# Moving one chunk of one-hot columns per half from the vector engine to the scalar engine, and re-dividing the work of splitting the table

A Trainium2 kernel in raw Bass, reviewed for correctness before it was run.

## The reference

~~~python
import numpy as np
import jax
import jax.numpy as jnp
def _softmax(x, axis=-1):
    return jax.nn.softmax(x, axis=axis)
def _gelu(x):
    return jax.nn.gelu(x, approximate=True)
def _silu(x):
    return jax.nn.silu(x)
def _sigmoid(x):
    return jax.nn.sigmoid(x)
def _layernorm(x, axis=-1, eps=1e-05):
    m = jnp.mean(x, axis=axis, keepdims=True)
    v = jnp.var(x, axis=axis, keepdims=True)
    return (x - m) / jnp.sqrt(v + eps)
def _scatter_add(tgt, idx, src, axis=0):
    return tgt.at[idx].add(src)
def _segment_sum(src, seg, n):
    return jax.ops.segment_sum(src, seg, n)
kernel_name = 'mk_rec_standalone_d1_rec_r8_12985b'
def setup_inputs(seed: int=0):
    np.random.seed(seed)
    _w = jnp.asarray
    def _rec_inputs():
        import jax
        import jax.numpy as jnp
        _rk = jax.random.key(seed)
        r_ids = jax.random.randint(jax.random.fold_in(_rk, 1), (512, 32, 20), 0, 12500, jnp.int32)
        r_lengths = jax.random.randint(jax.random.fold_in(_rk, 2), (512, 32), 0, 21, jnp.int32)
        return (r_ids, r_lengths)
    r_ids, r_lengths = _rec_inputs()
    def _L0_rec_setup():
        import jax, jax.numpy as jnp
        import numpy as np
        B, F, V, L, E = (512, 32, 12500, 20, 64)
        key = jax.random.key(seed)
        k1, k2, k3 = jax.random.split(key, 3)
        ids = jax.random.randint(k1, (B, F, L), 0, V, dtype=jnp.int64)
        lengths = jax.random.randint(k2, (B, F), 0, L + 1, dtype=jnp.int64)
        tables = jax.random.normal(k3, (F, V, E), dtype=jnp.float32) * 0.02
        return {'ids': ids, 'lengths': lengths, 'tables': tables}
    _L0_rec_all = _L0_rec_setup()
    _L0_rec_in = {k: v for k, v in _L0_rec_all.items() if k in ('tables',)}
    del _L0_rec_all
    return {'r_ids': r_ids, 'r_lengths': r_lengths, 'L0_rec_tables': _L0_rec_in['tables']}
def reference(r_ids, r_lengths, L0_rec_tables):
    import jax
    import jax.numpy as jnp
    def _L0_rec_ref(ids, lengths, tables):
        import jax, jax.numpy as jnp
        import numpy as np
        B, F, V, L, E = (512, 32, 12500, 20, 64)
        F_, V_, E_ = tables.shape
        Bq, _, L_ = ids.shape
        flat = tables.reshape(F_ * V_, E_)
        offs = jnp.arange(F_, dtype=ids.dtype)[None, :, None] * V_
        emb = flat[ids + offs]
        mask = (jnp.arange(L_) < lengths[..., None]).astype(emb.dtype)
        pooled = jnp.einsum('bfle,bfl->bfe', emb, mask)
        out = pooled.reshape(Bq, F_ * E_)
        return jnp.nan_to_num(out)
    y = _L0_rec_ref(r_ids, r_lengths, L0_rec_tables)
    return y
_drawn_inputs = setup_inputs
def setup_inputs(seed=0):
    import zlib
    import numpy as np
    out = dict(_drawn_inputs(seed))
    spreads = {}
    factors = {}
    for name, (base, spread) in spreads.items():
        noise = np.random.default_rng([zlib.crc32(name.encode()), seed]).standard_normal(out[name].shape)
        drawn = base * np.exp(spread * noise) if base else spread * noise
        out[name] = jnp.asarray(drawn.astype(out[name].dtype))
    for name, factor in factors.items():
        out[name] = (out[name] * factor).astype(out[name].dtype)
    return out
~~~

## The kernel before

This version passed the check below.

Parts that the change does not touch are left out, as marked.

~~~python
from contextlib import ExitStack
import concourse.bass as bass
from concourse import mybir
P = 128
M = 19
TRIO = 3
GROUP = 2 * TRIO
SETS = 2
PARTS = 3
CHUNKS = 7
PER_CHUNK = 6
PAIRS = PER_CHUNK // 2
AHEAD = 2
BUFFERS = 8
SLOTS = BUFFERS // 2
PUT_AT = 2
def turn(l):
    return l % 2
PARTED_AT = {0: 9, 2: 16, 5: 28}
HIGH_AT = {0: 7, 1: 12, 2: 19, 3: 22, 4: 24, 5: 25, 6: 34}
PARTED_BY_VECTOR = {5: 1, 7: 3, 9: 4, 11: 6}
MIDDLE_AT = {1: 14, 3: 20, 4: 26, 6: 32}
FIRST_GATHER = 45
PAIR_OF_TILES = 27
PER_BODY = 109
def add_stage(t):
    return 41 + 13 * t // 3
def since(l):
    return 6 * l // 5
READ_FIRST, READ_SECOND, CLEAN = 1, CHUNKS + 1, CHUNKS + 3
SKIP = 1 << 22
DMA_SCRATCH = 15 * 1024
FMAX = 3.4028234663852886e38
MAGIC = 12582912.0
BYTE_UNIT = 2.0 ** -6
UPPER = 256.0
ALU = mybir.AluOpType
ACT = mybir.ActivationFunctionType
F32 = mybir.dt.float32
F16 = mybir.dt.float16
# ... lines 41 to 45 left out
AX_X = mybir.AxisListType.X
def geometry(B, V):
    J = -(-V // P)
    HALF = B // 2
    return J, HALF, 1 + CHUNKS * PER_CHUNK
def build_embedding_bag(nc, ids, lengths, tables, lookup_ids, lookup_lengths, lookup_place, ramps, triangle,
                        out_counted, out_gathered):
    B, F, L = ids.shape
    _, V, E = tables.shape
    J, HALF, GROUPS = geometry(B, V)
    G = F - M
    BLOCKS = B // P
    TILES = BLOCKS * G
    RANKS = TILES * P
    RECORD = L + 1
    WIDE = J * TRIO
    ROOM = -(-WIDE // 4) * 4
    JC = J // CHUNKS
    CE = JC * E
    HALVES = M * 2
    N = HALVES * GROUPS
    P_COLUMNS = GROUPS + 1
    LAST = GROUPS - 1
    EVICTIONS = 1 + CHUNKS * PAIRS
    LAST_BAGS = HALF - LAST * GROUP
    LAST_WORDS = LAST_BAGS // 2
    BODIES = -(-TILES // BUFFERS)
    COLUMNS = BODIES * BUFFERS
    LAST_BODY = TILES - (BODIES - 1) * BUFFERS
    STAGES = 2 * CHUNKS
    assert LAST_BODY in (SLOTS, BUFFERS) and BUFFERS % 2 == 0 and BODIES > 1
    assert sorted(HIGH_AT) == sorted(HIGH_AT, key=HIGH_AT.get) == list(range(CHUNKS))
    assert J % CHUNKS == 0 and GROUPS * GROUP >= HALF and PER_CHUNK % 2 == 0 and CHUNKS * PER_CHUNK == LAST
    assert STAGES % AHEAD == 0 and P_COLUMNS % 2 == 0 and L < 32 and LAST_BAGS == 4 and 2 * EVICTIONS % SETS == 0
    assert L % 4 == 0 and TRIO * L <= 64 and WIDE <= 512 and HALF == 2 * P and 2 * PARTS * E <= 512
    assert (M - 1) * V + J * P <= F * V and F * V + SKIP < 1 << 24
    table_rows = tables.rearrange("f v e -> (f v) e")
    sorted_records = nc.dram_tensor("sorted_records", (RANKS, RECORD), I32, kind="Internal").ap()
    counted_bags = out_counted.rearrange("(h b) n -> h b n", h=2)
    counted_rows = counted_bags[:, 0:LAST * GROUP].rearrange("h (g x s) n -> g s h x n", x=2, s=TRIO)
    STORES = 2 * TRIO + LAST_WORDS
    added_at = {divmod(add_stage(t), STAGES): t for t in range(TILES)}
    assert add_stage(TILES - 1) < M * STAGES
    LEFT = TILES
    with ExitStack() as ctx:
        def sb(name, shape, dt):
            return ctx.enter_context(nc.sbuf_tensor(name, shape, dt))
        def psum(name, shape, dt):
            return ctx.enter_context(nc.psum_tensor(name, shape, dt))
        def sem(name):
            return ctx.enter_context(nc.semaphore(name))
        count_words = [sb(f"counts{h}", [P, J * HALF // 4], I32) for h in range(2)]
        words = [w[:].bitcast(I16).rearrange("p (j w) -> p j w", w=HALF // 2) for w in count_words]
        counts = [w[:].bitcast(F8).rearrange("p (j w x) -> p j w x", w=HALF // 2, x=2) for w in count_words]
        table = sb("table", [P, J * E], F32)
        parts = sb("parts", [P, J, PARTS, E], BF16)
        remains = sb("remains", [P, 2, CE], F32)
        onehot_p = sb("onehot_p", [P, AHEAD, PAIRS + 1, P, 2], BF16)
        onehot_j = sb("onehot_j", [P, AHEAD, PER_CHUNK + 1, ROOM], BF16)
        ramp = sb("ramp", [P, 2 * P + ROOM], F16)
        place = sb("place", [P, 2], F32)
        worth = sb("worth", [P, 2], F16)
        back_a_slot = sb("back_a_slot", [P, 1], F32)
        lane = sb("lane", [P, 1], I32)
        minus_eye = sb("minus_eye", [P, P], BF16)
        p_of = sb("p_of", [P, HALVES, P_COLUMNS], F16)
        j_of = sb("j_of", [P, N], F16)
        pooled = sb("pooled", [P, BLOCKS * E], F32)
        pooled_rows = pooled[:].rearrange("p (h x e) -> p h x e", h=2, x=2)
        row_now = sb("row_now", [P, BUFFERS, RECORD], I32)
        rows = sb("rows", [P, BUFFERS, L * E], F32)
        zeros = sb("zeros", [P, L * E], F32)
        records = sb("records", [P, TILES, RECORD], I32)
        gathered = sb("gathered", [P, BUFFERS * E], F32)
        place_now = sb("place_now", [P, BUFFERS], I32)
        rank = sb("rank", [P, TILES], I32)
        depth = sb("depth", [P, COLUMNS], I32)
        later = sb("later", [P, COLUMNS], I32)
        arrival = sb("arrival", [P, 2, COLUMNS], I32)
        is_nan = sb("is_nan", [P, max(BLOCKS, SLOTS) * E], U8)
        FIRST_HALVES = slice(0, 2)
        OTHER_HALVES = slice(2, HALVES)
        def columns(halves):
            return slice(halves.start * GROUPS, halves.stop * GROUPS)
        lookups = rows[:].rearrange("p s n -> p (s n)")
        look_id, look_len = (lookups[:, k * N:(k + 1) * N].bitcast(I32) for k in range(2))
# ... lines 132 to 134 left out
        def piece(n, dt=I32):
            at[0] += n
            v = scratch[:, at[0] - n:at[0]]
            return v if dt == I32 else v.bitcast(dt)
        id_tile = piece(TILES * L).rearrange("p (k n) -> p k n", k=BLOCKS)
        len_tile = piece(TILES)
# ... lines 141 to 145 left out
        length = piece(TILES, F32)
        has_room = piece(max((L + 1) * TILES, L * COLUMNS), F32)
        has = has_room[:, 0:(L + 1) * TILES]
        until = piece((L + 1) * TILES, F32)
# ... lines 150 to 154 left out
        turn_f, arrival_f = (until[:, 2 * x * COLUMNS:2 * (x + 1) * COLUMNS].rearrange("p (x t) -> p x t", x=2)
                             for x in range(2))
        halves = piece(P + L + 1).bitcast(F16)
        tri, has_sum, before_h = halves[:, 0:2 * P], halves[:, 2 * P:2 * P + L + 1], halves[:, 2 * P + L + 1:2 * (P + L + 1)]
        pairs = [psum(f"pairs{s}", [P, 2, 512], F32) for s in range(SETS)]
        rest = psum("rest", [P, 2, 512], F32)
# ... lines 161 to 166 left out
        triangle_in = sem("triangle_in")
        iotas_done = sem("iotas_done")
        prepared = sem("prepared")
        zeros_ready = sem("zeros_ready")
        table_in = [sem(f"table_in{c}") for c in range(CHUNKS)]
        rest_done = sem("rest_done")
        cut_middle_saved = sem("cut_middle_saved")
        high_saved = sem("high_saved")
        eye_ready = sem("eye_ready")
        rest_begun = sem("rest_begun")
        chunk_copied = sem("chunk_copied")
        rest_ready = sem("rest_ready")
        middle_ready = sem("middle_ready")
        low_ready = sem("low_ready")
        low_saved = sem("low_saved")
        parts_ready = sem("parts_ready")
        table_used = sem("table_used")
        onehots_ready = sem("onehots_ready")
        counted = sem("counted")
        counts_saved = sem("counts_saved")
        products_begun = sem("products_begun")
        sums_done = sem("sums_done")
        sums_read = sem("sums_read")
        pooled_scaled = sem("pooled_scaled")
        clean_step = sem("clean_step")
        pooled_ready = sem("pooled_ready")
        pooled_stored = sem("pooled_stored")
        lengths_in = sem("lengths_in")
        length_counts = sem("length_counts")
        ranked = sem("ranked")
        records_ready = sem("records_ready")
        records_out = sem("records_out")
        first_records_in = sem("first_records_in")
        depths_ready = sem("depths_ready")
        scanned = sem("scanned")
        buffer_ready = [sem(f"buffer_ready{k}") for k in range(BUFFERS)]
        rows_in = [[sem(f"rows_in{k}_{x}") for x in range(2)] for k in range(BUFFERS)]
        fill_begun = sem("fill_begun")
        halved = sem("halved")
        added = sem("added")
        gathered_ready = sem("gathered_ready")
        gathered_stored = [sem(f"gathered_stored{x}") for x in range(2)]
        def group(f, h, c, i):
            return f * (2 * GROUPS) + c * PER_CHUNK + (h * GROUPS + i + 1)
        def eviction(f, h, c, q):
            return f * (2 * EVICTIONS) + c * PAIRS + (h * EVICTIONS + q + 1)
        def eviction_at(stage, q):
            return eviction(stage // STAGES, stage // CHUNKS % 2, stage % CHUNKS, q)
        def slot(h, c, q):
            return (h * CHUNKS + c) * PAIRS + q
        by_vector = sorted(PARTED_BY_VECTOR.values())
        begun_in = {u: c for c, u in PARTED_AT.items()}
        high_in = {u: c for c, u in HIGH_AT.items()}
        middle_in = {u: c for c, u in MIDDLE_AT.items()}
        PARTED = len(PARTED_AT)
        def parted(f, c):
            return f * PARTED + sorted(PARTED_AT).index(c) + 1
        def whole(c):
            return table[:, c * CE:(c + 1) * CE]
        def both_halves(c):
            return whole(c).rearrange("p (x j e) -> p x j e", x=2, e=E)
        def rest_halves():
# ... lines 229 to 240 left out
        def lookup_group(c, i):
            return LAST if i < 0 else c * PER_CHUNK + i
        def onehot_set(h, c, i):
            return h % AHEAD if i < 0 else (h * CHUNKS + c) % AHEAD
        def buffer_p(i):
            return (0, 0) if i < 0 else (1 + i // 2, i % 2)
        def pair(h, c, q):
            return pairs[(h * EVICTIONS + c * PAIRS + q + 1) % SETS]
        def sorted_tile(t):
            return TILES - 1 - t // 2 if t % 2 == 0 else t // 2
        def column(t):
            return t % BUFFERS * BODIES + t // BUFFERS
# ... lines 253 to 256 left out
        def _(sp):
# ... lines 258 to 260 left out
            sp.dma_start(look_len[:, first], lookup_lengths[:, first]).then_inc(first_lookups_in, 16)
            sp.dma_start(ramp[:, 0:2 * P + WIDE], ramps).then_inc(ramps_in, 16)
            def load(f, c):
                src = table_rows[f * V:f * V + J * P, :].rearrange("(p j) e -> p (j e)", j=J)
                sp.dma_start(whole(c), src[:, c * CE:(c + 1) * CE]).then_inc(table_in[c], 16)
            def reload(f, c):
                if c < CHUNKS - 1:
                    sp.wait_ge(table_used, (f - 1) * (CHUNKS - 1) + c + 1)
                else:
                    sp.wait_ge(sums_done, 2 * f)
                load(f, c)
            def store(f):
                sp.wait_ge(pooled_ready, f + 1)
                for s in range(TRIO):
                    for h in range(2):
                        sp.dma_start(counted_rows[:, s, h, :, f * E:(f + 1) * E],
                                     pooled_rows[s:LAST * TRIO:TRIO, h]).then_inc(pooled_stored, 16)
                for w, there in enumerate((slice(LAST * GROUP, HALF, 3), slice(LAST * GROUP + 1, HALF - 1))):
                    sp.dma_start(counted_bags[:, there, f * E:(f + 1) * E],
                                 pooled_rows[LAST * TRIO + w:LAST * TRIO + w + 1]).then_inc(pooled_stored, 16)
# ... lines 281 to 313 left out
        def _(pool):
# ... lines 315 to 327 left out
            for k in range(BLOCKS):
                pool.wait_ge(records_ready, k + 1)
                for t in range(k * G, (k + 1) * G):
                    nc.gpsimd.indirect_dma_start(
                        out=sorted_records, out_offset=bass.IndirectOffsetOnAxis(ap=rank[:, t:t + 1], axis=0),
                        in_=records[:, t, :], in_offset=None).then_inc(records_out, 16)
            pool.wait_ge(records_out, 16 * TILES)
            for t in range(BUFFERS):
# ... lines 336 to 339 left out
            def gather(b, k):
                pool.wait_ge(buffer_ready[k], b * 32 + 16)
                pool.sem_inc(fill_begun, 1)
                n = pool.value_load(depth[0:1, bass.ds(b + column(k), 1)], min_val=2, max_val=L)
                start = b * PER_BODY + (FIRST_GATHER + PAIR_OF_TILES * (k // 2))
                if k % 2:
                    start = start + pool.value_load(later[0:1, bass.ds(b + column(k), 1)], min_val=0, max_val=PAIR_OF_TILES)
                with ExitStack() as deeper:
                    for l in range(L):
                        if l > 1:
                            deeper.enter_context(pool.If(n > l))
                        if l % 2 == 0:
                            pool.wait_ge(counted, start + since(l))
                            pool.sem_inc(fill_begun, 1)
                        nc.gpsimd.indirect_dma_start(
                            out=rows[:, k, l * E:(l + 1) * E], out_offset=None, in_=table_rows,
                            in_offset=bass.IndirectOffsetOnAxis(ap=row_now[:, k, l:l + 1], axis=0),
                            bounds_check=last_row, oob_is_err=False).then_inc(rows_in[k][turn(l)], 16)
            def put(b, x):
                pool.wait_ge(gathered_ready, b * 2 + (x + 1))
                pool.sem_inc(fill_begun, 1)
                for k in range(x * SLOTS, (x + 1) * SLOTS):
                    nc.gpsimd.indirect_dma_start(
                        out=out_gathered, out_offset=bass.IndirectOffsetOnAxis(ap=place_now[:, k:k + 1], axis=0),
                        in_=gathered[:, k * E:(k + 1) * E], in_offset=None).then_inc(gathered_stored[x], 16)
            def body(b, first, tiles=BUFFERS):
                for k in range(tiles):
# ... lines 367 to 380 left out
        def _(act):
            act.dma_start(len_tile.rearrange("p (k f) -> p k f", k=BLOCKS),
                          lengths[:, M:F].rearrange("(k p) f -> p k f", p=P)).then_inc(lengths_in, 16)
            act.dma_start(tri, triangle).then_inc(triangle_in, 16)
            act.dma_start(id_tile, ids[:, M:F, :].rearrange("(k p) f l -> p k (f l)", p=P)).then_inc(gather_ids_in, 16)
            def save_counts(f, h, c, q):
                act.wait_ge(counted, eviction(f, h, c, q) + 1)
                if q < 0:
                    dst = words[h][:, :, LAST * TRIO:LAST * TRIO + LAST_WORDS]
                    src = pair(h, c, q)[:, 0, 0:WIDE].rearrange("p (j b) -> p j b", b=TRIO)[:, :, 0:LAST_WORDS]
                else:
                    g = lookup_group(c, 2 * q)
                    dst = words[h][:, :, g * TRIO:(g + 2) * TRIO].rearrange("p j (t b) -> p j t b", t=2)
                    src = pair(h, c, q)[:, :, 0:WIDE].rearrange("p t (j b) -> p j t b", b=TRIO)
                nc.scalar.activation(dst, src, ACT.Copy).then_inc(counts_saved, 1)
            def copy_chunk(f, c):
                if f == 0 and c == min(PARTED_AT):
                    act.wait_ge(rest_begun, 1)
                elif parted(f, c) > 1:
                    act.wait_ge(low_saved, parted(f, c) - 1)
                act.wait_ge(table_in[c], f * 16 + 16)
                nc.scalar.activation(rest_halves(), both_halves(c), ACT.Copy).then_inc(chunk_copied, 1)
            def save_high(f, c):
                act.wait_ge(table_in[c], f * 16 + 16)
                uppers = whole(c).bitcast(I16).rearrange("p (j e y) -> p j e y", e=E, y=2)[:, :, :, 1]
                nc.scalar.activation(part_rows(0, c).bitcast(I16), uppers, ACT.Copy).then_inc(high_saved, 1)
            def save_middle(f, c):
                act.wait_ge(rest_ready, parted(f, c))
                nc.scalar.activation(part_halves(1, c), rest_halves(), ACT.Copy).then_inc(middle_ready, 1)
            def save_low(f, c):
                act.wait_ge(low_ready, parted(f, c))
                nc.scalar.activation(part_halves(2, c), rest_halves(), ACT.Copy).then_inc(low_saved, 1)
            def save_cut_middle(f, c):
                act.wait_ge(rest_done, f * len(by_vector) + by_vector.index(c) + 1)
                nc.scalar.activation(part_rows(1, c), remains_of(c), ACT.Copy).then_inc(cut_middle_saved, 1)
            for f in range(M):
                for h in range(2):
                    save_counts(f, h, 0, -1)
                    for c in range(CHUNKS):
                        for q in range(PAIRS):
                            save_counts(f, h, c, q)
                            u = slot(h, c, q)
                            if u - 2 in begun_in:
                                save_low(f, begun_in[u - 2])
                            if u - 1 in begun_in:
                                save_middle(f, begun_in[u - 1])
                            if u in begun_in:
                                copy_chunk(f, begun_in[u])
                            if u in high_in:
                                save_high(f, high_in[u])
                            if u in middle_in:
                                save_cut_middle(f, middle_in[u])
        @block.tensor
        def _(pe):
            def count(f, h, c, q):
                n = eviction(f, h, c, q)
                free = n - (SETS - 2 if h == 0 and c == 0 and q < 1 else SETS - 1)
                if not known(free, 1):
                    pe.wait_ge(counts_saved, free)
                for x in range(1 if q < 0 else 2):
                    i = -1 if q < 0 else 2 * q + x
                    pe.wait_ge(onehots_ready, group(f, h, c, i) + 1)
                    s = onehot_set(h, c, i)
                    k, side = buffer_p(i)
                    last = nc.tensor.matmul(pair(h, c, q)[:, x, 0:WIDE], onehot_p[:, s, k, :, side],
                                            onehot_j[:, s, i + 1, 0:WIDE], start=True, stop=True)
                last.then_inc(counted, 1)
            def multiply(h, j0, j1):
                for j in range(j0, j1):
                    for k in range(HALF // P):
                        last = nc.tensor.matmul(sums[h][:, k * PARTS * E:(k + 1) * PARTS * E],
                                                counts[h][:, j, :, k], parts[:, j].rearrange("p t e -> p (t e)"),
                                                start=(j == 0 and k == 0), stop=(j == J - 1), skip_group_check=True)
                if j1 == J:
                    last.then_inc(sums_done, 1)
                elif h == 1 and j1 % JC == 0:
                    last.then_inc(table_used, 1)
            def begin_rest():
                pe.wait_ge(eye_ready, 1)
                pe.wait_ge(ramps_in, 32)
                for x in range(2):
                    last = nc.tensor.matmul(rest[:, x, :], minus_eye[:], ramp[:, 0:512], start=True, stop=True)
                last.then_inc(rest_begun, 1)
            def take_away(part, c, done):
                for x in range(2):
                    taken = part_halves(1, c)[:, x] if part else upper_half(c, x)
                    last = nc.tensor.matmul(rest[:, x, 0:CE // 2], minus_eye[:], taken,
                                            start=False, stop=True, skip_group_check=True)
                last.then_inc(done, 1)
            def part_table(f, u):
                if u - 2 in begun_in:
                    pe.wait_ge(middle_ready, parted(f, begun_in[u - 2]))
                    take_away(1, begun_in[u - 2], low_ready)
                if u - 1 in begun_in:
                    pe.wait_ge(chunk_copied, parted(f, begun_in[u - 1]))
                    take_away(0, begun_in[u - 1], rest_ready)
            def phase(f, h, with_counts=True, with_products=True):
                if with_counts:
                    count(f, h, 0, -1)
                if with_products:
                    pe.wait_ge(counts_saved, eviction(f, h, 0, -1))
                    free = 2 * f + (h - 1)
                    if not known(free, 1):
                        pe.wait_ge(sums_read, free)
                    pe.sem_inc(products_begun, 1)
                for c in range(CHUNKS):
                    for q in range(PAIRS):
                        if with_counts:
                            count(f, h, c, q)
                        if with_products:
                            if h == 1 and q == 0:
                                pe.wait_ge(high_saved, f * CHUNKS + (c + 1))
                                if c in PARTED_AT:
                                    pe.wait_ge(low_saved, parted(f, c))
                                else:
                                    pe.wait_ge(parts_ready, f * (CHUNKS - PARTED) + by_vector.index(c) + 1)
                                pe.sem_inc(products_begun, 1)
                            multiply(1 - h, c * JC + q * JC // PAIRS, c * JC + (q + 1) * JC // PAIRS)
                        if with_counts:
                            part_table(f, slot(h, c, q))
            def rank_lengths():
                pe.wait_ge(triangle_in, 16)
                pe.wait_ge(length_counts, 1)
                nc.tensor.matmul(sums[0][:, 0:L + 1], tri[:, 0:P], has_sum, start=True, stop=False)
                nc.tensor.matmul(sums[0][:, 0:L + 1], tri[:, P:2 * P], before_h, start=False, stop=True)
# ... lines 506 to 509 left out
            phase(0, 1)
            with pe.Fori(1, M) as f:
                for h in range(2):
                    phase(f, h)
            phase(M, 0, with_counts=False)
        @block.vector
        def _(dve):
# ... lines 517 to 521 left out
            def rows_of_block(k):
                idx = records[:, k * G:(k + 1) * G, 0:L]
                lens = len_tile[:, k * G:(k + 1) * G].unsqueeze(2).to_broadcast([P, G, L])
                if k:
                    dve.wait_ge(records_ready, k)
                nc.vector.tensor_tensor(masked, position, lens, ALU.is_ge)
                step(nc.vector.tensor_tensor(idx, id_tile[:, k, :].rearrange("p (f l) -> p f l", l=L), first_row, ALU.add))
                nc.vector.scalar_tensor_tensor(out=idx, in0=masked, scalar=float(SKIP), in1=idx,
                                               op0=ALU.mult, op1=ALU.add).then_inc(records_ready, 1)
            def by_value(x):
                return x.rearrange("p (v t) -> p v t", t=TILES)
            def over_tiles(x):
                return x.unsqueeze(2).to_broadcast([P, L + 1, TILES])
            def count_lengths():
                step(nc.vector.tensor_scalar(length, len_tile, 0.0, float(L), ALU.max, ALU.min))
                step(nc.vector.tensor_tensor(by_value(has), length.unsqueeze(1).to_broadcast([P, L + 1, TILES]),
                                             over_tiles(value), ALU.is_equal))
                step(nc.vector.tensor_tensor_scan(until, has, has, 0.0, ALU.add, ALU.max))
                ends = by_value(until)[:, :, TILES - 1]
                nc.vector.memset(before[:, 0:1], 0.0)
# ... lines 542 to 544 left out
            def rank_bags():
# ... lines 546 to 549 left out
                step(nc.vector.tensor_tensor(by_value(until), by_value(until), over_tiles(shift), ALU.add))
                step(nc.vector.tensor_tensor(until, until, has, ALU.mult))
                step(nc.vector.tensor_reduce(out=rank_f, in_=until.rearrange("p (v t) -> p t v", t=TILES),
                                             axis=AX_X, op=ALU.add))
                nc.vector.tensor_copy(rank[:], rank_f)
            def find_depths():
                fits = has_room[:, 0:COLUMNS * L].rearrange("p (t l) -> p t l", l=L)
                step(nc.vector.tensor_tensor(fits, below[:, 1:L + 1].unsqueeze(1).to_broadcast([P, COLUMNS, L]),
                                             last_rank.unsqueeze(2).to_broadcast([P, COLUMNS, L]), ALU.is_le))
                step(nc.vector.tensor_reduce(out=depth_f, in_=fits, axis=AX_X, op=ALU.add))
                step(nc.vector.tensor_reduce(out=runs_f, in_=fits.rearrange("p t (q x) -> p t q x", x=4)[:, :, :, 1::2],
                                             axis=AX_X, op=ALU.add))
                step(nc.vector.tensor_reduce(out=turn_f[:, 1, :], in_=runs_f, axis=AX_X, op=ALU.add))
                step(nc.vector.tensor_scalar(depth_f, depth_f, 2.0, None, ALU.max))
                step(nc.vector.tensor_scalar(turn_f[:, 1, :], turn_f[:, 1, :], 1.0, None, ALU.max))
                nc.vector.tensor_scalar(later[:], depth_f, -1.2, PAIR_OF_TILES - 2.0, ALU.mult, ALU.add)
                step(nc.vector.tensor_copy(depth[:], depth_f))
                step(nc.vector.tensor_tensor(turn_f[:, 0, :], depth_f, turn_f[:, 1, :], ALU.subtract))
                for k in range(BUFFERS):
                    mine = slice(column(k), column(k) + BODIES)
                    for x in range(2):
                        nc.vector.tensor_tensor_scan(arrival_f[:, x, mine], turn_f[:, x, mine], turn_f[:, x, mine], 0.0,
                                                     ALU.add, ALU.max).then_inc(scanned, 1)
                dve.wait_ge(scanned, 2 * BUFFERS)
                step(nc.vector.tensor_scalar(arrival[:], arrival_f, 16.0, None, ALU.mult))
                dve.sem_inc(depths_ready, 1)
            def columns_of_lookups(halves):
                part = columns(halves)
                a, b = work_a[:, part], work_b[:, part]
                step(nc.vector.tensor_scalar(a, look_id[:, part], 1.0 / J, 0.5 / J - 0.5, ALU.mult, ALU.add))
                step(nc.vector.tensor_scalar(b, a, MAGIC, MAGIC, ALU.add, ALU.subtract))
                nc.vector.tensor_copy(p_of[:, halves, 0:GROUPS], b.rearrange("p (h g) -> p h g", g=GROUPS))
                step(nc.vector.scalar_tensor_tensor(out=a, in0=b, scalar=-float(J), in1=look_id[:, part],
                                                    op0=ALU.mult, op1=ALU.add))
                step(nc.vector.tensor_scalar(b, a, float(TRIO), place[:, 1:2], ALU.mult, ALU.add))
                step(nc.vector.scalar_tensor_tensor(out=j_of[:, part], in0=look_len[:, part], scalar=place[:, 0:1], in1=b,
                                                    op0=ALU.is_gt, op1=ALU.mult))
                last = j_of[:, part].rearrange("p (h g) -> p h g", g=GROUPS)[:, :, LAST]
                step(nc.vector.tensor_scalar(last, last, back_a_slot[:], None, ALU.add))
            def weigh_lookups():
                moved = 2 * L - 0.5
                nc.vector.tensor_scalar(worth[:, 0:1], lane[:], 63.5, UPPER - 1, ALU.is_gt, ALU.mult)
                nc.vector.tensor_scalar(worth[:, 1:2], lane[:], moved, UPPER - 1, ALU.is_gt, ALU.mult)
                step(nc.vector.tensor_scalar(back_a_slot[:], lane[:], moved, None, ALU.is_gt))
                nc.vector.scalar_tensor_tensor(out=back_a_slot[:], in0=lane[:], scalar=63.5, in1=back_a_slot[:],
                                               op0=ALU.is_gt, op1=ALU.subtract)
                step(nc.vector.tensor_scalar(worth[:], worth[:], 1.0, None, ALU.add))
            def negate_eye():
                dve.wait_ge(ramps_in, 32)
                nc.vector.tensor_scalar(minus_eye[:], ramp_twice[:, :, 0], lane[:], -1.0, ALU.is_equal,
                                        ALU.mult).then_inc(eye_ready, 1)
            def prepare(c):
                if c == 0:
                    rank_bags()
                    dve.wait_ge(gather_ids_in, 16)
                if c < BLOCKS:
                    rows_of_block(c)
                elif c == BLOCKS:
                    find_depths()
                elif c == BLOCKS + 1:
                    dve.wait_ge(other_lookups_in, 32)
                    columns_of_lookups(OTHER_HALVES)
                    dve.sem_inc(lookups_read, 1)
            ramp_twice = ramp[:, 0:2 * P].rearrange("p (n x) -> p n x", x=2)
            def single(f, h):
                if f:
                    dve.wait_ge(counted, eviction(f - 1, h, 0, -1) + 1)
                n = (2 * f + h) * GROUPS + LAST
                s = onehot_set(h, 0, -1)
                nc.vector.tensor_scalar(onehot_p[:, s, 0, :, 0], ramp_twice[:, :, 0], p_of[:, 2 * f + h, LAST:LAST + 1], None,
                                        ALU.is_equal)
                nc.vector.tensor_scalar(onehot_j[:, s, 0, :], ramp[:, 2 * P:], j_of[:, n:n + 1], worth[:, 1:2],
                                        ALU.is_equal, ALU.mult).then_inc(onehots_ready, 1)
            def onehots(f, h, c, i):
                n = (2 * f + h) * GROUPS + lookup_group(c, i)
                s = onehot_set(h, c, i)
                if i == 0:
                    stage = f * STAGES + h * CHUNKS + c
                    if stage >= AHEAD:
                        dve.wait_ge(counted, eviction_at(stage - AHEAD, PAIRS - 1) + 1)
                    of_chunk = p_of[:, 2 * f + h, c * PER_CHUNK:(c + 1) * PER_CHUNK].rearrange("p (k x) -> p k x", x=2)
                    nc.vector.tensor_tensor(onehot_p[:, s, 1:, :, :], ramp_twice.unsqueeze(1).to_broadcast([P, PAIRS, P, 2]),
                                            of_chunk.unsqueeze(2).to_broadcast([P, PAIRS, P, 2]), ALU.is_equal)
                nc.vector.tensor_scalar(onehot_j[:, s, i + 1, :], ramp[:, 2 * P:], j_of[:, n:n + 1], worth[:, 0:1],
                                        ALU.is_equal, ALU.mult).then_inc(onehots_ready, 1)
            def cut_rest(f, c):
                dve.wait_ge(table_in[c], f * 16 + 16)
                uppers = whole(c).bitcast(BF16).rearrange("p (j e y) -> p j e y", e=E, y=2)[:, :, :, 1]
                nc.vector.tensor_tensor(remains_of(c), table_rows_of(c), uppers, ALU.subtract).then_inc(rest_done, 1)
            def cut_low(f, c):
                dve.wait_ge(cut_middle_saved, f * len(by_vector) + by_vector.index(c) + 1)
                nc.vector.tensor_tensor(part_rows(2, c), remains_of(c), part_rows(1, c),
                                        ALU.subtract).then_inc(parts_ready, 1)
            cleaned = [0]
            def nan_to_num(x):
                w = x.shape[1]
                cleaned[0] += 2
                nc.vector.tensor_tensor(is_nan[:, 0:w], x, x, ALU.not_equal).then_inc(clean_step, 1)
                nc.vector.tensor_scalar(x, x, FMAX, -FMAX, ALU.min, ALU.max).then_inc(clean_step, 1)
                dve.wait_ge(clean_step, cleaned[0])
                return nc.vector.copy_predicated(x, is_nan[:, 0:w], zeros[:, 0:1].to_broadcast([P, w]))
            def read_sums(f, h):
                dve.wait_ge(sums_done, 2 * f + h + 1)
# ... lines 653 to 658 left out
            def clean_pooled(f):
                dve.wait_ge(sums_read, 2 * f + 3)
                nc.vector.tensor_scalar(pooled[:], pooled[:], 1.0 / BYTE_UNIT, None, ALU.mult).then_inc(pooled_scaled, 1)
                dve.wait_ge(pooled_scaled, f + 1)
                nan_to_num(pooled[:]).then_inc(pooled_ready, 1)
# ... lines 664 to 686 left out
            def chunk(f, h, c):
                stage = h * CHUNKS + c
                if c == 0:
                    single(f, h)
                for i in range(PER_CHUNK):
                    onehots(f, h, c, i)
                    if stage in PARTED_BY_VECTOR and i == 1:
                        cut_rest(f, PARTED_BY_VECTOR[stage])
                    if stage - 1 in PARTED_BY_VECTOR and i == 4:
                        cut_low(f, PARTED_BY_VECTOR[stage - 1])
                if f and stage == READ_FIRST:
                    read_sums(f - 1, 0)
# ... lines 699 to 702 left out
                if (f, stage) in added_at:
                    add_rows(added_at[f, stage])
            nc.vector.memset(ramp[:, 2 * P + WIDE:], 0.0)
            nc.vector.memset(zeros[:], 0.0).then_inc(zeros_ready, 1)
            dve.sem_inc(sums_read, 1)
# ... lines 708 to 725 left out
def kernel(r_ids, r_lengths, L0_rec_tables):
# ... lines 727 to 730 left out
    B, F, L = ids.shape
    _, V, E = tables.shape
    J, HALF, GROUPS = geometry(B, V)
    TILES = B // P * (F - M)
# ... lines 735 to 746 left out
    arrays = {
# ... lines 748 to 753 left out
        "ramps": np.tile(ramps, (P, 1)),
# ... lines 755 to 757 left out
    args = [nc.dram_tensor(n, a.shape, mybir.dt.from_np(a.dtype), kind="ExternalInput").ap()
            for n, a in arrays.items()]
    args.append(nc.dram_tensor("out_counted", (B, M * E), F32, kind="ExternalOutput").ap())
    args.append(nc.dram_tensor("out_gathered", (TILES * P, E), F32, kind="ExternalOutput").ap())
# ... lines 762 to 766 left out
~~~

## The change

The vector engine builds every one-hot column set for the counting matmuls, so the change gives one chunk per half (`BY_SCALAR = 3, 6`) to the scalar engine. That engine squares the distance between the ramp and the wanted column, then takes `Relu(w - w * square)`, which is the weight at distance zero and zero elsewhere. In exchange, chunk 0 of the table is now split by the vector engine instead of through PSUM on the scalar and tensor engines. The semaphore arithmetic of `group` follows the smaller number of vector increments.

~~~diff
--- before.py
+++ after.py
@@ -15,12 +15,15 @@
 SLOTS = BUFFERS // 2
 PUT_AT = 2
 def turn(l):
     return l % 2
-PARTED_AT = {0: 9, 2: 16, 5: 28}
-HIGH_AT = {0: 7, 1: 12, 2: 19, 3: 22, 4: 24, 5: 25, 6: 34}
-PARTED_BY_VECTOR = {5: 1, 7: 3, 9: 4, 11: 6}
-MIDDLE_AT = {1: 14, 3: 20, 4: 26, 6: 32}
+PARTED_AT = {2: 16, 5: 28}
+HIGH_AT = {0: 9, 1: 12, 2: 19, 3: 22, 4: 24, 5: 25, 6: 34}
+PARTED_BY_VECTOR = {4: 0, 5: 1, 7: 3, 9: 4, 11: 6}
+MIDDLE_AT = {0: 11, 1: 14, 3: 20, 4: 26, 6: 32}
+BY_SCALAR = 3, 6
+SQUARES_AT = {1: (0, 1), 3: (2, 3), 5: (4, 5)}, {33: (0, 1), 35: (2, 3), 36: (4, 5)}
+ONEHOTS_AT = 7, 37
 FIRST_GATHER = 45
 PAIR_OF_TILES = 27
 PER_BODY = 109
 def add_stage(t):
@@ -104,8 +107,11 @@
         onehot_j = sb("onehot_j", [P, AHEAD, PER_CHUNK + 1, ROOM], BF16)
         ramp = sb("ramp", [P, 2 * P + ROOM], F16)
         place = sb("place", [P, 2], F32)
         worth = sb("worth", [P, 2], F16)
+        weights = sb("weights", [P, 2], F32)
+        minus_j = sb("minus_j", [P, HALVES, PER_CHUNK], F32)
+        squares = sb("squares", [P, PER_CHUNK, ROOM], BF16)
         back_a_slot = sb("back_a_slot", [P, 1], F32)
         lane = sb("lane", [P, 1], I32)
         minus_eye = sb("minus_eye", [P, P], BF16)
         p_of = sb("p_of", [P, HALVES, P_COLUMNS], F16)
@@ -181,8 +187,12 @@
         low_saved = sem("low_saved")
         parts_ready = sem("parts_ready")
         table_used = sem("table_used")
         onehots_ready = sem("onehots_ready")
+        minus_ready = sem("minus_ready")
+        squared = sem("squared")
+        scalar_onehots = sem("scalar_onehots")
+        count_begun = sem("count_begun")
         counted = sem("counted")
         counts_saved = sem("counts_saved")
         products_begun = sem("products_begun")
         sums_done = sem("sums_done")
@@ -205,10 +215,12 @@
         halved = sem("halved")
         added = sem("added")
         gathered_ready = sem("gathered_ready")
         gathered_stored = [sem(f"gathered_stored{x}") for x in range(2)]
+        IN_HALF = 1 + (CHUNKS - 1) * PER_CHUNK + 1
         def group(f, h, c, i):
-            return f * (2 * GROUPS) + c * PER_CHUNK + (h * GROUPS + i + 1)
+            made = 0 if i < 0 else 1 + sum(1 if x == BY_SCALAR[h] else PER_CHUNK for x in range(c))
+            return f * (2 * IN_HALF) + (h * IN_HALF + made + max(i, 0))
         def eviction(f, h, c, q):
             return f * (2 * EVICTIONS) + c * PAIRS + (h * EVICTIONS + q + 1)
         def eviction_at(stage, q):
             return eviction(stage // STAGES, stage // CHUNKS % 2, stage % CHUNKS, q)
@@ -412,9 +424,20 @@
                 nc.scalar.activation(part_halves(2, c), rest_halves(), ACT.Copy).then_inc(low_saved, 1)
             def save_cut_middle(f, c):
                 act.wait_ge(rest_done, f * len(by_vector) + by_vector.index(c) + 1)
                 nc.scalar.activation(part_rows(1, c), remains_of(c), ACT.Copy).then_inc(cut_middle_saved, 1)
+            def square(f, h, i):
+                made = nc.scalar.activation(squares[:, i, :], ramp[:, 2 * P:], ACT.Square, bias=minus_j[:, 2 * f + h, i:i + 1])
+                if i == PER_CHUNK - 1:
+                    made.then_inc(squared, 1)
+            def scalar_chunk(f, h):
+                s = onehot_set(h, BY_SCALAR[h], 0)
+                act.wait_ge(squared, f * 2 + (h + 1))
+                nc.scalar.activation(onehot_j[:, s, 1:, :], squares[:], ACT.Relu, bias=weights[:, 0:1],
+                                     scale=weights[:, 1:2]).then_inc(scalar_onehots, 1)
             for f in range(M):
+                if f < 2:
+                    act.wait_ge(minus_ready, 2 * f + 2)
                 for h in range(2):
                     save_counts(f, h, 0, -1)
                     for c in range(CHUNKS):
                         for q in range(PAIRS):
@@ -425,8 +448,12 @@
                             if u - 1 in begun_in:
                                 save_middle(f, begun_in[u - 1])
                             if u in begun_in:
                                 copy_chunk(f, begun_in[u])
+                            if u == ONEHOTS_AT[h]:
+                                scalar_chunk(f, h)
+                            for i in SQUARES_AT[h].get(u, ()):
+                                square(f, h, i)
                             if u in high_in:
                                 save_high(f, high_in[u])
                             if u in middle_in:
                                 save_cut_middle(f, middle_in[u])
@@ -438,9 +465,14 @@
                 if not known(free, 1):
                     pe.wait_ge(counts_saved, free)
                 for x in range(1 if q < 0 else 2):
                     i = -1 if q < 0 else 2 * q + x
-                    pe.wait_ge(onehots_ready, group(f, h, c, i) + 1)
+                    if i < 0 or c != BY_SCALAR[h]:
+                        pe.wait_ge(onehots_ready, group(f, h, c, i) + 1)
+                    elif i == 0:
+                        pe.wait_ge(onehots_ready, group(f, h, c, i) + 1)
+                        pe.wait_ge(scalar_onehots, f * 2 + (h + 1))
+                        pe.sem_inc(count_begun, 1)
                     s = onehot_set(h, c, i)
                     k, side = buffer_p(i)
                     last = nc.tensor.matmul(pair(h, c, q)[:, x, 0:WIDE], onehot_p[:, s, k, :, side],
                                             onehot_j[:, s, i + 1, 0:WIDE], start=True, stop=True)
@@ -585,16 +617,23 @@
                 step(nc.vector.scalar_tensor_tensor(out=j_of[:, part], in0=look_len[:, part], scalar=place[:, 0:1], in1=b,
                                                     op0=ALU.is_gt, op1=ALU.mult))
                 last = j_of[:, part].rearrange("p (h g) -> p h g", g=GROUPS)[:, :, LAST]
                 step(nc.vector.tensor_scalar(last, last, back_a_slot[:], None, ALU.add))
+                for h in range(2):
+                    c = BY_SCALAR[h]
+                    these = slice(halves.start + h, halves.stop, 2)
+                    of_half = j_of[:].rearrange("p (h g) -> p h g", g=GROUPS)[:, these, c * PER_CHUNK:(c + 1) * PER_CHUNK]
+                    nc.vector.tensor_scalar(minus_j[:, these, :], of_half, -1.0, None, ALU.mult).then_inc(minus_ready, 1)
             def weigh_lookups():
                 moved = 2 * L - 0.5
                 nc.vector.tensor_scalar(worth[:, 0:1], lane[:], 63.5, UPPER - 1, ALU.is_gt, ALU.mult)
                 nc.vector.tensor_scalar(worth[:, 1:2], lane[:], moved, UPPER - 1, ALU.is_gt, ALU.mult)
                 step(nc.vector.tensor_scalar(back_a_slot[:], lane[:], moved, None, ALU.is_gt))
                 nc.vector.scalar_tensor_tensor(out=back_a_slot[:], in0=lane[:], scalar=63.5, in1=back_a_slot[:],
                                                op0=ALU.is_gt, op1=ALU.subtract)
                 step(nc.vector.tensor_scalar(worth[:], worth[:], 1.0, None, ALU.add))
+                nc.vector.tensor_copy(weights[:, 0:1], worth[:, 0:1])
+                nc.vector.tensor_scalar(weights[:, 1:2], worth[:, 0:1], -1.0, None, ALU.mult)
             def negate_eye():
                 dve.wait_ge(ramps_in, 32)
                 nc.vector.tensor_scalar(minus_eye[:], ramp_twice[:, :, 0], lane[:], -1.0, ALU.is_equal,
                                         ALU.mult).then_inc(eye_ready, 1)
@@ -627,10 +666,15 @@
                     stage = f * STAGES + h * CHUNKS + c
                     if stage >= AHEAD:
                         dve.wait_ge(counted, eviction_at(stage - AHEAD, PAIRS - 1) + 1)
                     of_chunk = p_of[:, 2 * f + h, c * PER_CHUNK:(c + 1) * PER_CHUNK].rearrange("p (k x) -> p k x", x=2)
-                    nc.vector.tensor_tensor(onehot_p[:, s, 1:, :, :], ramp_twice.unsqueeze(1).to_broadcast([P, PAIRS, P, 2]),
-                                            of_chunk.unsqueeze(2).to_broadcast([P, PAIRS, P, 2]), ALU.is_equal)
+                    made = nc.vector.tensor_tensor(onehot_p[:, s, 1:, :, :],
+                                                   ramp_twice.unsqueeze(1).to_broadcast([P, PAIRS, P, 2]),
+                                                   of_chunk.unsqueeze(2).to_broadcast([P, PAIRS, P, 2]), ALU.is_equal)
+                    if c == BY_SCALAR[h]:
+                        made.then_inc(onehots_ready, 1)
+                if c == BY_SCALAR[h]:
+                    return
                 nc.vector.tensor_scalar(onehot_j[:, s, i + 1, :], ramp[:, 2 * P:], j_of[:, n:n + 1], worth[:, 0:1],
                                         ALU.is_equal, ALU.mult).then_inc(onehots_ready, 1)
             def cut_rest(f, c):
                 dve.wait_ge(table_in[c], f * 16 + 16)
~~~

## The check

The check is the build for the chip, then a run in the instruction-level simulator with its race detector on. The run must end, and the outputs must be finite and agree with the reference within bounds. The ways it can end:

A. it passes
B. a data race: two accesses to the same memory (SBUF, PSUM or DRAM) that nothing orders, a PSUM bank conflict among them
C. a semaphore race: a wait that different increments can meet, or an increment or clear that is not ordered with a wait and can change what the wait sees
D. deadlock or hang: instructions wait on each other for ever, whether the build finds the cycle, the simulator stops, or the run times out
E. NaN or inf turns up in an output or on the way
F. wrong values: finite, but they differ from the reference by more than the check allows
G. a read of memory that was never written or still holds another tile's data, or an access out of bounds
H. the build refuses the kernel: no space, an operand or instruction that the hardware rules do not allow, or a check of the builder such as low-precision accumulation
I. the chip stops the program with an error

## The review, before the run

**onehots_ready.** Each half now gives 1 (single) + 6·6 + 1 = 38 increments, which is `IN_HALF`. For h=0, chunk 3 has made = 19 and waits for 20, and chunk 4 starts at 21. For h=1, chunk 6 waits for 38 + 38 = 76, the total per table. In the scalar chunk the increment sits on the `onehot_p` write that covers all six groups, so matmuls with i > 0 need no further wait.

**onehot_j, set 1.** Stages 3 and 13 both use set 1.
- `scalar_chunk` runs after the save of slot 7 or 37. That save waits for `counted` past stage 1 (slots 3–5) or stage 11 (slots 33–35), so the earlier readers are done.
- The tensor engine waits `scalar_onehots >= f * 2 + (h + 1)` before its first matmul of the chunk.
- The vector engine's next write to the set, two stages later, waits for `counted` of this chunk.
- Index 0, which `single` uses, lies outside `1:`.

**squares.** There is one buffer. The wait on `squared` orders its reads after the sixth square, and the earlier squares complete in order. The next squares (slot 33, or slot 1 of the next table) follow a `counted` value for which the tensor engine had already waited on `scalar_onehots`. Overwriting is therefore ordered, even if in-order issue does not count.

**minus_j, weights, ramp.** `columns_of_lookups` gives two increments per call and has two slices, hence 2 and 4. The scalar waits are 2 at f=0 and 4 at f=1.
- Stepped slices give halves 0 and 1, then 2,4,…,36 and 3,5,…,37, and the index `2 * f + h` matches them.
- `j_of` is read after a `step`.
- `weights` has no increment of its own. But `columns_of_lookups` needs `back_a_slot`, so `weigh_lookups` precedes it, and `minus_ready` covers `weights`.
- The ramp load and its padding memset reach the scalar engine through one-hots and `counted` before slot 1.
- The f=1 wait needs only `prepare(5)`, which must run before table 1 uses its lookups.

**Table splitting.** `PARTED` is 2 and `by_vector` is [0,1,3,4,6]. `parts_ready`, `rest_done` and `cut_middle_saved` therefore all stride by 5, and the PSUM-route semaphores by 2.
- Chunk 0 is cut at stage 4, its middle saved after slot 11, its low part cut at stage 5. The products need it at slot 21.
- At slot 11 the scalar engine waits for vector work at stage 4, which needs only stage 2 counted. There is no cycle.
- Chunk 1's `cut_rest` comes at stage 5, i=1, before chunk 0's `cut_low` at i=4, so two `remains` buffers are live. If `remains_of`, which is not shown, alternates by position in `by_vector`, they are 0 and 1. Chunk 3 reuses buffer 0 two stages later, after `counted` of stage 5.
- The reload of chunk 0 still follows `table_used`, behind products that waited for `parts_ready`.

**Numerics.** Both sides are integers below 2048, exact in fp16. The ScalarE page ("ScalarE: Activation LUTs") states that scale and bias are applied before the function. Square gives 0, or at least 1; bf16 rounding cannot bring 1 below 1. Relu gives w = 1 or 256, or zero. The invalid marker 0 must miss the ramp, as in the old equality test. The two padding columns are initialised and never read by a matmul.

**Build.** The new tensors take 3552 + 912 + 8 bytes per partition. The visible tensors were about 196,000 bytes. The SBUF page ("SBUF — State Buffer") gives 224 KiB active, so 209 KiB remain beside `DMA_SCRATCH`. That leaves room if `scratch` is a view of an existing buffer, which its hidden definition leaves open.

Least trust: SBUF space, given the trimmed `DMA_SCRATCH`, then the hidden `remains_of`.

A 76%, B 6%, C 2%, D 4%, E 1%, F 3%, G 1%, H 6%, I 1%.

Forecast: A

## The result

The version passed the check. It also gave the right result on a Trainium2 chip.

## An earlier try

An earlier version of this change failed with a data race:

~~~text
RaceCondition: Single-core race (core 0)
READ(squares) without proper synchronization with prior op WRITE(squares) which is Activation instruction #15, but this READ is only synchronized with Activation instructions through #14.
Prior Instruction I-3820 : ACT Activation out=[dt.bfloat16@squares_set+1184:[[1776, 128], [1, 296]]] in=[dt.float16@ramp_set+256:[[552, 128], [1, 296]], dt.float32@minus_j_set+4:[[228, 128], [1, 1]], 1, 0] func=ActivationFunctionType.Square 
Current Instruction I-3826 : ACT Activation out=[dt.bfloat16@onehot_j_set+2368:[[4144, 128], [1, 1776]]] in=[dt.bfloat16@squares_set:[[1776, 128], [1, 1776]], dt.float32@weights_set:[[2, 128], [1, 1]], dt.float32@weights_set+1:[[2, 128], [1, 1]], 0] func=ActivationFunctionType.Relu  update:S[scalar_onehots]++1
~~~

From that version to this one:

~~~diff
--- before.py
+++ after.py
@@ -183,18 +183,19 @@
         chunk_copied = sem("chunk_copied")
         rest_ready = sem("rest_ready")
         middle_ready = sem("middle_ready")
         low_ready = sem("low_ready")
         low_saved = sem("low_saved")
         parts_ready = sem("parts_ready")
         table_used = sem("table_used")
         onehots_ready = sem("onehots_ready")
         minus_ready = sem("minus_ready")
+        squared = sem("squared")
         scalar_onehots = sem("scalar_onehots")
         count_begun = sem("count_begun")
         counted = sem("counted")
         counts_saved = sem("counts_saved")
         products_begun = sem("products_begun")
         sums_done = sem("sums_done")
         sums_read = sem("sums_read")
         pooled_scaled = sem("pooled_scaled")
         clean_step = sem("clean_step")
@@ -419,21 +420,24 @@
                 act.wait_ge(rest_ready, parted(f, c))
                 nc.scalar.activation(part_halves(1, c), rest_halves(), ACT.Copy).then_inc(middle_ready, 1)
             def save_low(f, c):
                 act.wait_ge(low_ready, parted(f, c))
                 nc.scalar.activation(part_halves(2, c), rest_halves(), ACT.Copy).then_inc(low_saved, 1)
             def save_cut_middle(f, c):
                 act.wait_ge(rest_done, f * len(by_vector) + by_vector.index(c) + 1)
                 nc.scalar.activation(part_rows(1, c), remains_of(c), ACT.Copy).then_inc(cut_middle_saved, 1)
             def square(f, h, i):
-                nc.scalar.activation(squares[:, i, :], ramp[:, 2 * P:], ACT.Square, bias=minus_j[:, 2 * f + h, i:i + 1])
+                made = nc.scalar.activation(squares[:, i, :], ramp[:, 2 * P:], ACT.Square, bias=minus_j[:, 2 * f + h, i:i + 1])
+                if i == PER_CHUNK - 1:
+                    made.then_inc(squared, 1)
             def scalar_chunk(f, h):
                 s = onehot_set(h, BY_SCALAR[h], 0)
+                act.wait_ge(squared, f * 2 + (h + 1))
                 nc.scalar.activation(onehot_j[:, s, 1:, :], squares[:], ACT.Relu, bias=weights[:, 0:1],
                                      scale=weights[:, 1:2]).then_inc(scalar_onehots, 1)
             for f in range(M):
                 if f < 2:
                     act.wait_ge(minus_ready, 2 * f + 2)
                 for h in range(2):
                     save_counts(f, h, 0, -1)
                     for c in range(CHUNKS):
                         for q in range(PAIRS):
~~~

## Which parts matter

Each of these was run through the same check:

- the change without its part at lines 442 to 589 (from `pe.wait_ge(onehots_ready, group(f, h, c, i) + 1)`) of the kernel before: deadlocked ("DeadlockException: Deadlock detected! / simulate(): machine quiescent with 17 timeline(s) still parked — deadlock: /   core 0 I-3802: parked on SemWait { wait: SyncWait { sync_type: semaphore, id: 129, ant_name: Some("minus_ready"), wait_mode: sem_ge_imm, wait_value: Some(2), wait_reg: None }, receive_overhead_ns: 4 }")

## Why

**squares, the place where the earlier try failed.** Six `Square` activations write it and one `Relu` activation on the same engine reads it. The earlier try relied on program order alone, and the detector refused it. Its message points at table 0, half 0, group 4: `squares_set+1184` is 4 · 296, and `minus_j_set+4` is half 0, group 4.

The message also shows why groups 0 to 3 were not named. `scalar_chunk` runs after the save of slot 7, which waits on `counted`. For slot 7 the tensor engine had waited for `counts_saved` to reach 7, which means the saves through slot 5. Squares 0 to 3 come before the save of slot 5 in the scalar stream, so this round trip covers them. Groups 4 and 5 come after it in `SQUARES_AT[0][5]`. If the three opening DMAs are counted, the save of slot 5 is scalar instruction 14 and group 4 is 15, as the message says.

The cure is `made.then_inc(squared, 1)` on the sixth square, with `act.wait_ge(squared, f * 2 + (h + 1))` before the read. There is one increment per half, so the wait value equals the number of increments due. Together with the round trip, this one increment was accepted for all six writes. In half 1 the round trip from slot 37 reaches only the saves through slot 35, so there it covers groups 0 and 1 alone.

**squares, written again.** The next squares start at slot 33, or at slot 1 of the next table. Each follows a `counted` value that the tensor engine gave after `pe.wait_ge(scalar_onehots, f * 2 + (h + 1))`, so the `Relu` has finished.

**onehot_j, set 1.** Stage 1 reads this set through slot 5, and stage 11 reads it through slot 35. `ONEHOTS_AT = 7, 37` places the write after the saves of slots 7 and 37, whose `counted` waits lie past those reads.
- Slot 4 instead of 7 would hang on `squared`, because the last squares of half 0 stand later in the same stream, at slot 5. With the squares moved earlier too, it would write while slot 5 may still read (not run).
- Slot 9 would hang. The scalar save of slot 9 comes before the `Relu` in its stream, while the tensor engine waits for that `Relu` before slot 9's matmul (not run).

**minus_j and weights.** `act.wait_ge(minus_ready, 2 * f + 2)` for f = 0 and 1 asks for 2 and then 4. Each of the two calls of `columns_of_lookups` gives two increments. In the run without the part at lines 442 to 589 the kernel deadlocked on `minus_ready` at value 2. The waiter stands at the top of the scalar loop, before any save. The increments that would release it end `columns_of_lookups` on the vector engine and were in the removed part. That run shows the increments are needed. It says nothing separate about the tensor engine's new waits, which the same part holds.

**onehots_ready.** A scalar chunk gives one increment instead of six, so a half gives 1 + 36 + 1 = 38, which is `IN_HALF`. `group` counts the same way: chunk 3 of half 0 waits for 20 and chunk 6 of half 1 for 76. With the old formula each half would ask for five more than arrive, until the tensor engine stalled (not run).

**Numerics.** Ramp and column are whole numbers, so the square is 0 or at least 1. `Relu(w - w * square)` is then w or 0.

The evidence does not settle each of these orderings one by one. The lines of `remains_of` and `scratch` are left out, so buffer alternation and SBUF space rest on the pass alone.

## On a chip

This version also gave the right result on a Trainium2 chip. No run above shows its speed. The page "ScalarE: Activation LUTs" puts a switch of table set at about 2.66 µs and lists relu and copy in every set; whether `Square` costs a switch beside them is not shown by any run above.

## The review in hindsight

The forecast was right. The deciding step for the riskiest buffer was "The wait on `squared` orders its reads after the sixth square, and the earlier squares complete in order", and the earlier try shows that this wait decides between a race and a pass. The `minus_ready` count, "hence 2 and 4", also names a line whose loss was shown to deadlock.

One gap is real. The review did not ask what would order the read without `squared`. Working back from slot 7 through `counted` and `counts_saved` gives the saves through slot 5, so in half 0 groups 4 and 5 are left uncovered; from slot 37 in half 1 it gives the saves through slot 35, so groups 2 to 5 are. That would have marked `squares` as the place to trust least. The review gave that to SBUF space and `remains_of`, whose lines are not printed.

## What to carry to other kernels

When work moves to another engine in several steps through a buffer, give the step that reads a semaphore wait on the last step that writes, even when both run on one engine: the race detector refused program order alone. Check as well what makes the earlier writes complete before the last one; for DMAs, queue order is not always enough. A round trip through other engines may already cover the early writes, so count exactly how far it reaches. When a producer's increments per trip change, recount every wait value on that semaphore, and check that each new wait has its increments.
